# A change to a kernel

A Trainium2 kernel in Tile for eight cores. Each change is traced through the code before it is run; then its result is given, and at the end why.

## The inputs

From the reference program:

~~~python
kernel_name = 'mk_conv_seq_d2_conv_nchw512_64207e'
def setup_float32(seed: int = 0):
    np.random.seed(seed)
    _w = jnp.asarray
    def _rec_inputs():
        import jax
        import jax.numpy as jnp
        _gk = jax.random.key(0)
        x = -0.0002928 + 1 * jax.random.normal(jax.random.fold_in(_gk, 1), (8, 512, 32, 32), jnp.float32)
        return x
    x = _rec_inputs()
    def _L0_conv_setup():
        import jax, jax.numpy as jnp
        import numpy as np
        GROUPS = 8
        N_HEADS = 8
        EPS = 1e-05
        key = jax.random.key(0)
        ks = jax.random.split(key, 3)
        B, C, H, W = (8, 512, 32, 32)
        x = jax.random.normal(ks[0], (B, C, H, W), dtype=jnp.float32)
        qkv_w = jax.random.normal(ks[1], (3 * C, C), dtype=jnp.float32) * (1.0 / np.sqrt(C))
        proj_w = jax.random.normal(ks[2], (C, C), dtype=jnp.float32) * (1.0 / np.sqrt(C))
        return {'x': x, 'norm_gamma': jnp.ones((C,), jnp.float32), 'norm_beta': jnp.zeros((C,), jnp.float32), 'qkv_w': qkv_w, 'qkv_b': jnp.zeros((3 * C,), jnp.float32), 'proj_w': proj_w, 'proj_b': jnp.zeros((C,), jnp.float32)}
    _L0_conv_all = _L0_conv_setup()
    _L0_conv_in = {k: v for k, v in _L0_conv_all.items() if k in ('norm_gamma', 'norm_beta', 'qkv_w', 'qkv_b', 'proj_w', 'proj_b', )}
    del _L0_conv_all
    def _L1_conv_setup():
        import jax, jax.numpy as jnp
        import numpy as np
        EPS = 1e-05
        GROUPS = 8
        NUM_HEADS = 8
        def _group_norm(x, w, b):
            B, C, H, W = x.shape
            xg = x.reshape(B, GROUPS, -1)
            mean = xg.mean(axis=-1, keepdims=True)
            var = xg.var(axis=-1, keepdims=True)
            xn = ((xg - mean) * jax.lax.rsqrt(var + EPS)).reshape(B, C, H, W)
            return xn * w[None, :, None, None] + b[None, :, None, None]
        key = jax.random.key(0)
        ks = jax.random.split(key, 6)
        C = 512
        s = 1.0 / np.sqrt(C)
        return {'x': jax.random.normal(ks[0], (8, C, 32, 32), dtype=jnp.float32), 'gn_w': jnp.ones((C,), jnp.float32), 'gn_b': jnp.zeros((C,), jnp.float32), 'wq': jax.random.normal(ks[1], (C, C), jnp.float32) * s, 'bq': jnp.zeros((C,), jnp.float32), 'wk': jax.random.normal(ks[2], (C, C), jnp.float32) * s, 'bk': jnp.zeros((C,), jnp.float32), 'wv': jax.random.normal(ks[3], (C, C), jnp.float32) * s, 'bv': jnp.zeros((C,), jnp.float32), 'wp': jax.random.normal(ks[4], (C, C), jnp.float32) * s, 'bp': jnp.zeros((C,), jnp.float32)}
    _L1_conv_all = _L1_conv_setup()
    _L1_conv_in = {k: v for k, v in _L1_conv_all.items() if k in ('gn_w', 'gn_b', 'wq', 'bq', 'wk', 'bk', 'wv', 'bv', 'wp', 'bp', )}
    del _L1_conv_all
    return {
        "x": x,
        "L0_conv_norm_gamma": _L0_conv_in["norm_gamma"],
        "L0_conv_norm_beta": _L0_conv_in["norm_beta"],
        "L0_conv_qkv_w": _L0_conv_in["qkv_w"],
        "L0_conv_qkv_b": _L0_conv_in["qkv_b"],
        "L0_conv_proj_w": _L0_conv_in["proj_w"],
        "L0_conv_proj_b": _L0_conv_in["proj_b"],
        "L1_conv_gn_w": _L1_conv_in["gn_w"],
        "L1_conv_gn_b": _L1_conv_in["gn_b"],
        "L1_conv_wq": _L1_conv_in["wq"],
        "L1_conv_bq": _L1_conv_in["bq"],
        "L1_conv_wk": _L1_conv_in["wk"],
        "L1_conv_bk": _L1_conv_in["bk"],
        "L1_conv_wv": _L1_conv_in["wv"],
        "L1_conv_bv": _L1_conv_in["bv"],
        "L1_conv_wp": _L1_conv_in["wp"],
        "L1_conv_bp": _L1_conv_in["bp"],
    }
def setup_inputs():
    return {k: jnp.asarray(v).astype(jnp.bfloat16) for k, v in setup_float32(0).items()}
~~~

## The kernel

This version passes the check below.

~~~python
from contextlib import ExitStack
import concourse.bass as bass
from concourse import mybir
from concourse.masks import make_identity
from concourse.libnrt import PhysicalAddress, get_dma_mask_from_physical, logical_to_physical_core_id
BF = mybir.dt.bfloat16
F32 = mybir.dt.float32
I32 = mybir.dt.int32
ACT = mybir.ActivationFunctionType
ALU = mybir.AluOpType
AX = mybir.AxisListType
ET = mybir.EngineType
P = 128
C = 512
S = 1024
KT = 4
NP = 4
HD = 64
EPS = 1e-5
SCALE = 0.125
LAG = 6
EBUFS = 14
def input_shard_spec():
    return {"x": (("core_a", "core_b", "hbm"), None, None, None)}
def kernel(tc, ins, outs):
    nc = tc.nc
    out = outs[0].rearrange("b c h w -> b c (h w)")
    x_dram = ins["x"].rearrange("b c h w -> (b c) (h w)")
    with ExitStack() as ctx:
        const = ctx.enter_context(tc.sbuf_pool(name="const", bufs=1))
        big = ctx.enter_context(tc.sbuf_pool(name="big", bufs=1))
        act = ctx.enter_context(tc.sbuf_pool(name="act", bufs=1))
        epool = ctx.enter_context(tc.sbuf_pool(name="epool", bufs=14))
        small = ctx.enter_context(tc.sbuf_pool(name="small", bufs=2))
        ps_s = ctx.enter_context(tc.psum_pool(name="ps_s", bufs=2))
        ps_o = ctx.enter_context(tc.psum_pool(name="ps_o", bufs=2))
        ps_m = ctx.enter_context(tc.psum_pool(name="ps_m", bufs=2))
        ctx.enter_context(tc.manual_schedule(engines={ET.PE}))
        x_sb = big.tile([P, KT, S], BF, name="x_sb")
        for kt in range(KT):
            eng = nc.scalar if kt % 2 else nc.sync
            eng.dma_start(out=x_sb[:, kt, :], in_=x_dram[kt * P:(kt + 1) * P, :])
        ident = const.tile([P, P], BF, name="ident")
        make_identity(nc, ident[:])
        half = const.tile([P, KT], F32, name="half")
        nc.gpsimd.memset(half[:], -0.5)
        names = ((("L0_conv_norm_gamma", 4), ("L0_conv_norm_beta", 4), ("L0_conv_qkv_b", 8), ("L0_conv_proj_b", 4)),
                 (("L1_conv_gn_w", 4), ("L1_conv_gn_b", 4), ("L1_conv_bq", 4), ("L1_conv_bk", 4), ("L1_conv_bp", 4)))
        rows, vb = [], []
        for i, bias in enumerate((ins["L0_conv_qkv_b"][2 * C:3 * C], ins["L1_conv_bv"])):
            rw = const.tile([20, P], BF, name=f"rows{i}")
            off = 0
            for name, n in names[i]:
                nc.gpsimd.dma_start(out=rw[off:off + n, :], in_=ins[name][0:n * P].rearrange("(k p) -> k p", p=P))
                off += n
            rows.append(rw)
            t = const.tile([P, C], BF, name=f"vb{i}")
            nc.gpsimd.dma_start(out=t[:], in_=bias.rearrange("(o c) -> o c", o=1).to_broadcast((P, C)))
            vb.append(t)
        wq = [big.tile([P, KT, C], BF, name=f"wq{i}") for i in range(2)]
        wk = [big.tile([P, KT, C], BF, name=f"wk{i}") for i in range(2)]
        wv = [big.tile([P, KT, C], BF, name=f"wv{i}") for i in range(2)]
        wp = [big.tile([P, KT, C], BF, name=f"wp{i}") for i in range(2)]
        W0 = ins["L0_conv_qkv_w"]
        def tload(dst, src):
            nc.sync.dma_start_transpose(out=dst, in_=src[:, :] if not isinstance(src, bass.AP) else src)
        tload(wq[0][:, :, 0:P], W0[0:P, :])
        tload(wk[0][:, :, 0:P], W0[C:C + P, :])
        tload(wv[0][:], W0[2 * C:3 * C, :])
        tload(wq[0][:, :, P:C], W0[P:C, :])
        tload(wk[0][:, :, P:C], W0[C + P:2 * C, :])
        tload(wp[0][:], ins["L0_conv_proj_w"])
        tload(wq[1][:], ins["L1_conv_wq"])
        tload(wk[1][:], ins["L1_conv_wk"])
        tload(wv[1][:], ins["L1_conv_wv"])
        tload(wp[1][:], ins["L1_conv_wp"])
        gmat = const.tile([P, 3, P], F32, name="gmat")
        nc.vector.memset(gmat[:], 0.0)
        for i, wgt in enumerate((1.0 / 64, 0.75 / 64, 1.0 / 65536)):
            for g in range(2):
                nc.vector.memset(gmat[g * 64:g * 64 + 64, i, g * 64:g * 64 + 64], wgt)
        vecs = const.tile([P, 40], F32, name="vecs")
        def load_vecs(i):
            tp = ps_m.tile([P, 512], BF, name="m")
            nc.tensor.transpose(tp[:, 0:20], rows[i][:], ident[0:20, 0:20])
            nc.vector.tensor_copy(vecs[:, i * 20:i * 20 + 20], tp[:, 0:20])
        def keep_warm(n):
            ps = ps_s.tile([P, 2, 512], F32, name="s")
            for i in range(n):
                nc.tensor.matmul(ps[:, i % 2, :], x_sb[:, 0, 0:P], x_sb[:, 0, 0:512], start=True, stop=True, skip_group_check=True)
        gam, bet = [vecs[:, 0:4], vecs[:, 20:24]], [vecs[:, 4:8], vecs[:, 24:28]]
        qb, kb = [vecs[:, 8:12], vecs[:, 28:32]], [vecs[:, 12:16], vecs[:, 32:36]]
        pb = [vecs[:, 16:20], vecs[:, 36:40]]
        recv = big.tile([P, 7, KT, S], BF, name="recv")
        flat = x_sb[:].rearrange("p k s -> p (k s)")
        rflat = recv[:].rearrange("p r k s -> p (r k s)")
        chunks = [(0, 512), (512, 256), (768, 256)]
        ych = {s0: flat[:, KT * s0:KT * (s0 + sl)].rearrange("p (k s) -> p k s", k=KT) for s0, sl in chunks}
        rch = {s0: rflat[:, 7 * KT * s0:7 * KT * (s0 + sl)].rearrange("p (r k s) -> p r k s", r=7, k=KT) for s0, sl in chunks}
        x1 = act.tile([P, KT, S], F32, name="x1")
        recs = const.tile([P, 2, 160], F32, name="recs")
        def finish_norm(li, gp):
            def t(name):
                return small.tile([P, KT], F32, name=name)
            mu, e2, nv, u, ms, y, sc, ym, sh = (t(n) for n in ("mu", "e2", "nv", "u", "ms", "y", "sc", "ym", "sh"))
            nc.vector.tensor_copy(mu[:], gp[:, :, 0])
            nc.vector.tensor_scalar_add(e2[:], gp[:, :, 1], EPS)
            nc.vector.tensor_mul(nv[:], mu[:], mu[:])
            nc.vector.tensor_sub(nv[:], nv[:], e2[:])
            nc.vector.tensor_scalar(u[:], nv[:], -1.0, EPS, ALU.mult, ALU.max)
            nc.gpsimd.tensor_tensor(y[:], u[:], half[:], ALU.pow)
            nc.vector.tensor_mul(ms[:], mu[:], gam[li])
            nc.vector.tensor_mul(sc[:], y[:], gam[li])
            nc.vector.tensor_mul(ym[:], y[:], ms[:])
            nc.vector.tensor_sub(sh[:], bet[li], ym[:])
            return sc, sh
        def apply_norm(xin, sc, sh):
            xn = act.tile([P, KT, S], BF, name="xn")
            for c in range(2):
                cs = slice(c * 512, c * 512 + 512)
                for kt in range(KT):
                    if kt == 3:
                        nc.scalar.activation(xn[:, kt, cs], xin[:, kt, cs], ACT.Identity, bias=sh[:, kt:kt + 1], scale=sc[:, kt:kt + 1])
                    else:
                        nc.vector.tensor_scalar(xn[:, kt, cs], xin[:, kt, cs], sc[:, kt:kt + 1], sh[:, kt:kt + 1], ALU.mult, ALU.add)
            return xn
        def second_moment(st, mv):
            nc.vector.scalar_tensor_tensor(st[:, 1:2], mv[:, 0:1], mv[:, 0:1], mv[:, 1:2], ALU.mult, ALU.add)
        def norm0():
            st = small.tile([P, KT, 2], F32, name="st0")
            bn = small.tile([P, 5, 6], F32, name="bn0")
            acc = small.tile([P, 2, 2], F32, name="acc")
            junk = epool.tile([P, 2, 512], BF, name="e")
            jk = junk[:].rearrange("p a b -> p (a b)")
            def on_dve(kt, pieces, slot):
                for i in range(pieces):
                    nc.vector.bn_stats(bn[:, slot + i, :], x_sb[:, kt, i * 512:i * 512 + 512])
                nc.vector.bn_aggr(st[:, kt, :], bn[:, slot:slot + pieces, :])
                second_moment(st[:, kt, :], st[:, kt, :])
            def on_act(kt, c0, n, i):
                nc.scalar.activation(jk[:, 0:n], x_sb[:, kt, c0:c0 + n], ACT.Identity, accum_out=acc[:, i, 0:1])
                nc.scalar.activation(jk[:, 0:n], x_sb[:, kt, c0:c0 + n], ACT.Square, accum_out=acc[:, i, 1:2])
            on_dve(0, 2, 0)
            on_dve(2, 2, 2)
            on_act(1, 0, S, 0)
            on_dve(3, 1, 4)
            nc.vector.tensor_scalar_mul(st[:, 3, :], st[:, 3, :], 0.5)
            on_act(3, 512, 512, 1)
            nc.vector.tensor_scalar_mul(st[:, 1, :], acc[:, 0, :], 1.0 / S)
            nc.vector.scalar_tensor_tensor(st[:, 3, :], acc[:, 1, :], 1.0 / S, st[:, 3, :], ALU.mult, ALU.add)
            keep_warm(11)
            load_vecs(0)
            gp = ps_m.tile([P, 512], F32, name="m")
            nc.tensor.matmul(gp[:, 0:8], gmat[:, 0, :], st[:].rearrange("p a b -> p (a b)"), start=True, stop=True)
            sc, sh = finish_norm(0, gp[:, 0:8].rearrange("p (k s) -> p k s", k=KT))
            keep_warm(4)
            load_vecs(1)
            keep_warm(4)
            return apply_norm(x_sb, sc, sh)
        bn1 = const.tile([P, KT, 3, 6], F32, name="bn1")
        sum1 = const.tile([P, KT, 2], F32, name="sum1")
        sq1 = const.tile([P, 256], BF, name="sq1")
        def norm1():
            st = small.tile([P, KT, 2], F32, name="st1")
            for kt in range(KT):
                nc.vector.bn_aggr(st[:, kt, :], bn1[:, kt, :, :])
                second_moment(st[:, kt, :], st[:, kt, :])
            gp = ps_m.tile([P, 512], F32, name="m")
            nc.tensor.matmul(gp[:, 0:8], gmat[:, 1, :], st[:].rearrange("p a b -> p (a b)"), start=True, stop=False)
            nc.tensor.matmul(gp[:, 0:8], gmat[:, 2, :], sum1[:].rearrange("p a b -> p (a b)"), start=False, stop=True)
            sc, sh = finish_norm(1, gp[:, 0:8].rearrange("p (k s) -> p k s", k=KT))
            keep_warm(10)
            return apply_norm(x1, sc, sh)
        def layer(li, xn, proj_out, units, chunks):
            q_sb = [act.tile([P, S], BF, name=f"q{p}") for p in range(NP)]
            k_sb = [act.tile([P, S], BF, name=f"k{p}") for p in range(NP)]
            v_sb = act.tile([P, 8, 8, 65], BF, name="v_sb")
            nc.gpsimd.memset(v_sb[:, :, :, 64:65], 1.0)
            o_sb = act.tile([P, 8, C], BF, name="o_sb")
            ot_sb = act.tile([P, KT, S], BF, name="ot_sb")
            groups = []
            clk = {"pe": 0.0, "act": 0.0, "dve": 0.0, "mode": 128}
            misc = [0.0, 0.0]
            ready = {}
            def dve(t, dur):
                clk["dve"] = max(clk["dve"], t) + dur
                return clk["dve"]
            def pe(t, dur, mode=128):
                clk["pe"] = max(clk["pe"], t) + dur + (109 if clk["mode"] != mode else 0)
                clk["mode"] = mode
                return clk["pe"]
            def add(key, mm, evac, t, cols, dur, n=KT):
                groups.append({"key": key, "mm": mm, "evac": evac, "t": t, "cols": cols, "dur": dur, "i": 0, "n": n})
            def addqk(kind, p, c0, cl):
                w, dst, bias = (wk[li], k_sb[p], kb[li]) if kind == "k" else (wq[li], q_sb[p], qb[li])
                def mm(ps, kt):
                    nc.tensor.matmul(ps[:, 0:cl], w[:, kt, p * P:(p + 1) * P], xn[:, kt, c0:c0 + cl], start=kt == 0, stop=kt == KT - 1)
                def evac(ps):
                    nc.vector.tensor_scalar_add(dst[:, c0:c0 + cl], ps[:, 0:cl], bias[:, p:p + 1])
                add((kind, p, c0), mm, evac, 1000.0 * (c0 // 512), cl, 120 + cl * 1.05)
            def addv(p, th):
                def mm(ps, i):
                    t, kt = th * 4 + i // KT, i % KT
                    nc.tensor.matmul(ps[:, i // KT * P:(i // KT + 1) * P], xn[:, kt, t * P:(t + 1) * P], wv[li][:, kt, p * P:(p + 1) * P],
                                     start=i == 0, stop=i == 4 * KT - 1, skip_group_check=True)
                def evac(ps):
                    nc.vector.tensor_tensor(v_sb[:, th * 4:th * 4 + 4, 2 * p:2 * p + 2, 0:64], ps[:].rearrange("p (t h d) -> p t h d", t=4, h=2),
                                            vb[li][:, p * P:(p + 1) * P].rearrange("p (h d) -> p h d", h=2).unsqueeze(1).to_broadcast([P, 4, 2, 64]), ALU.add)
                add(("v", p, th), mm, evac, 1000.0 * th, P, 658, 4 * KT)
            def addproj(ot, s0, sl, t):
                def mm(ps, ct):
                    nc.tensor.matmul(ps[:, 0:sl], wp[li][:, ct, ot * P:(ot + 1) * P], ot_sb[:, ct, s0:s0 + sl], start=ct == 0, stop=ct == KT - 1)
                add(("o", ot, s0), mm, lambda ps: proj_out(ot, s0, sl, ps), t, sl, (65 + sl * 1.3) * (1 if li else 2))
            seen = set()
            for p, s0, sl in units:
                if p not in seen:
                    seen.add(p)
                    addqk("k", p, 0, 512)
                    addqk("q", p, s0, sl)
                    addv(p, 0)
                    addqk("k", p, 512, 512)
                    addv(p, 1)
                else:
                    addqk("q", p, s0, sl)
            steps = [(ui, j) for ui, (p, s0, sl) in enumerate(units) for j in range(8 * sl // 512)]
            nst = len(steps)
            etiles, ops, done_cols, exp_done, pv_done, o_done = {}, {}, {}, {}, {}, {}
            tq = []
            def take_misc(dt, t_done=None):
                return ps_m.tile([P, 512], dt, name="m")
            def group_ready(g):
                return max(g["t"], misc[0]) if g["i"] == 0 else 0.0
            def run_mm(g):
                t0 = group_ready(g)
                if g["i"] == 0:
                    g["ps"] = take_misc(F32)
                    misc.pop(0)
                    misc.append(1e18)
                    g["slot"] = misc
                g["mm"](g["ps"], g["i"])
                end = pe(t0, g["cols"] * 0.514)
                g["i"] += 1
                if g["i"] == g["n"]:
                    g["evac"](g["ps"])
                    end = dve(end + 200, g["dur"])
                    misc[misc.index(1e18)] = end + 100
                    misc.sort()
                    ready[g["key"]] = end + 150
                    groups.remove(g)
            def find(key):
                for g in groups:
                    if g["key"] == key:
                        return g
                return None
            def s_keys(g):
                ui, j = steps[g]
                p, s0, sl = units[ui]
                return ("k", p, j * 512 // sl // 4 * 512), ("q", p, s0)
            def s_ready(g):
                t = 0.0
                for i in (g, g + 1):
                    for key in s_keys(i):
                        if key not in ready:
                            return None
                        t = max(t, ready[key])
                    if i >= EBUFS and i - EBUFS not in pv_done:
                        return None
                if g:
                    t = max(t, exp_done[g - 2] + 150, exp_done[g - 1] + 150 - 380)
                return t
            def s_step(g):
                ui, j = steps[g]
                p, s0, sl = units[ui]
                nt = 512 // sl
                ps = ps_s.tile([P, 2, 512], F32, name="s")
                for i in range(nt):
                    t = j * nt + i
                    for h in range(2):
                        r = slice(h * 64, h * 64 + 64)
                        nc.tensor.matmul(ps[:, h, i * sl:(i + 1) * sl], k_sb[p][r, t * P:(t + 1) * P], q_sb[p][r, s0:s0 + sl], start=i == 0, stop=i == nt - 1, skip_group_check=True)
                end = pe(exp_done[g - 2] + 150 if g > 1 else 0.0, 263, 64)
                e = epool.tile([P, 2, 512], BF, name="e")
                nc.scalar.activation(e[:], ps[:], ACT.Exp, scale=SCALE)
                clk["act"] = exp_done[g] = max(clk["act"], end + 200) + 904
                etiles[g] = e
            def pv_ready(g):
                if g >= nst or g not in exp_done:
                    return None
                ui, j = steps[g]
                p, s0, sl = units[ui]
                t = exp_done[g] + 150
                key = ("v", p, j * 512 // sl // 4)
                if key not in ready:
                    return None
                t = max(t, ready[key])
                if j == 0 and ui:
                    t = max(t, o_done[ui - 1] + 100)
                return t
            def pv_step(g):
                ui, j = steps[g]
                p, s0, sl = units[ui]
                nt = 512 // sl
                nb = sl // P
                t0 = pv_ready(g)
                if j == 0:
                    ops[ui] = [ps_o.tile([P, 512], F32, name="o") for _ in range(2)]
                e = etiles.pop(g)
                last = j == 8 // nt - 1
                for h in range(2):
                    o = ops[ui][h]
                    for i in range(nt):
                        t = j * nt + i
                        for b in range(nb):
                            nc.tensor.matmul(o[:, b * 65:b * 65 + 65], e[:, h, i * sl + b * P:i * sl + (b + 1) * P], v_sb[:, t, 2 * p + h, :], start=t == 0 and b == 0, stop=t == 7, skip_group_check=True)
                    end = pe(t0, 135)
                    if last:
                        ov = o[:, 0:nb * 65].rearrange("p (b d) -> p b d", b=nb)
                        rc = recs[:, li, (ui * 2 + h) * 4:(ui * 2 + h) * 4 + nb]
                        nc.vector.reciprocal(rc, ov[:, :, 64])
                        b0 = s0 // P
                        nc.vector.tensor_tensor(o_sb[:, b0:b0 + nb, (2 * p + h) * 64:(2 * p + h) * 64 + 64], ov[:, :, 0:64], rc.unsqueeze(2).to_broadcast([P, nb, 64]), ALU.mult)
                        o_done[ui] = dve(end + 200, 210 + sl * 0.55)
                pv_done[g] = end
                if last:
                    tq.append(ui)
            def t_ready(ui):
                return max(o_done[ui] + 150, misc[0])
            def transposes(ui):
                p, s0, sl = units[ui]
                nb = sl // P
                t0 = t_ready(ui)
                tp = take_misc(BF)
                for b in range(nb):
                    nc.tensor.transpose(tp[:, b * P:(b + 1) * P], o_sb[:, s0 // P + b, p * P:(p + 1) * P], ident[:])
                nc.vector.tensor_copy(ot_sb[:, p, s0:s0 + sl], tp[:, 0:sl])
                end = dve(pe(t0, nb * 66) + 200, 65 + sl * 0.52)
                misc[0] = end + 100
                misc.sort()
                for (c0, cl) in chunks:
                    ov = min(c0 + cl, s0 + sl) - max(c0, s0)
                    if ov > 0:
                        done_cols[c0] = done_cols.get(c0, 0) + ov
                        if done_cols[c0] == NP * cl:
                            for ot in range(KT):
                                addproj(ot, c0, cl, end + 150)
            sg = pv = 0
            while sg < nst or pv < nst or tq or groups:
                cand = []
                open_g = [g for g in groups if g["i"]]
                urgent = None
                if sg < nst:
                    r = s_ready(sg)
                    if r is not None:
                        cand.append((r, 0, "s"))
                    else:
                        for key in s_keys(sg) + s_keys(sg + 1):
                            urgent = urgent or find(key)
                if tq:
                    cand.append((t_ready(tq[0]), 1, "t"))
                r = pv_ready(pv)
                if r is not None:
                    cand.append((r, 2 if sg - pv > LAG or not groups else 4, "p"))
                elif pv < sg and urgent is None and sg - pv >= LAG:
                    ui, j = steps[pv]
                    p, s0, sl = units[ui]
                    urgent = find(("v", p, j * 512 // sl // 4))
                if groups:
                    g = open_g[0] if open_g else (urgent or groups[0])
                    cand.append((group_ready(g), 3, g))
                now = clk["pe"]
                best = min(cand, key=lambda c: (max(c[0], now), c[1]))
                what = best[2]
                if what == "s":
                    s_step(sg)
                    s_step(sg + 1)
                    sg += 2
                elif what == "t":
                    transposes(tq.pop(0))
                elif what == "p":
                    pv_step(pv)
                    pv += 1
                else:
                    run_mm(what)
        def proj0(ot, s0, sl, ps):
            xs = x1[:, ot, s0:s0 + sl]
            last = s0 == 768
            nc.vector.scalar_tensor_tensor(xs, ps[:, 0:sl], pb[0][:, ot:ot + 1], x_sb[:, ot, s0:s0 + sl], ALU.add, ALU.add,
                                           accum_out=sum1[:, ot, 0:1] if last else None)
            if last:
                nc.scalar.activation(sq1[:], xs, ACT.Square, accum_out=sum1[:, ot, 1:2])
            else:
                for c in range(s0, s0 + sl, 256):
                    nc.vector.bn_stats(bn1[:, ot, c // 256, :], x1[:, ot, c:c + 256])
        units = [(0, 0, 512), (0, 512, 256), (1, 0, 512), (2, 0, 512), (1, 512, 256), (3, 0, 512), (2, 512, 256), (3, 512, 256)]
        units += [(p, 768, 256) for p in range(NP)]
        layer(0, norm0(), proj0, units, chunks)
        groups = [list(range(8))]
        with tc.collective(replica_groups=groups, shared_outs=[recv[:]], sems=8) as cc:
            events = []
            def send(ev, o0, o1, s0, sl):
                yv = ych[s0][:, o0:o1, :]
                for arm in tc.SwitchCoreId([ET.Pool, ET.SP], n=256):
                    lg = arm.logical
                    r = lg % 8
                    node = arm.node_id_4
                    root = logical_to_physical_core_id(lg - r, node)
                    if r == 0:
                        rv = rch[s0][:, :, o0:o1, :]
                        if ev == 0:
                            cc.wait_entry_barrier(synchronizes=[recv[:]])
                        inc = 0
                        for rr in range(1, 8):
                            m = get_dma_mask_from_physical(logical_to_physical_core_id(lg + rr, node), root)
                            inc += bin(m).count("1")
                        nc.sync.dma_start(out=out[0, o0 * P:o1 * P, s0:s0 + sl].rearrange("(n p) s -> p n s", p=P), in_=yv)
                        cc.wait_inc(cc.sems[ev], inc, acquire=[rv])
                        for ot in range(o0, o1):
                            nc.sync.dma_start(out=out[1:8, ot * P:(ot + 1) * P, s0:s0 + sl].rearrange("b p s -> p b s"),
                                              in_=rch[s0][:, :, ot, :])
                    else:
                        pa = PhysicalAddress.from_phys(root, node_id=node)
                        m = get_dma_mask_from_physical(arm.pa.phys, root)
                        cc.remote_dma(rch[s0][:, r - 1, o0:o1, :], yv, remote_sem=cc.sems[ev],
                                      pid=pa.pnc, routing_id=pa.rid, dma_engine_mask=m)
            def proj1(ot, s0, sl, ps):
                nc.vector.scalar_tensor_tensor(ych[s0][:, ot, :], ps[:, 0:sl], pb[1][:, ot:ot + 1], x1[:, ot, s0:s0 + sl], ALU.add, ALU.add)
                n = 1 if s0 == 768 else 2
                if ot % n == n - 1:
                    send(len(events), ot + 1 - n, ot + 1, s0, sl)
                    events.append((ot, s0))
            layer(1, norm1(), proj1, units, chunks)
~~~

## The check

Each version is built for the chip and then run in the instruction-level simulator with its race detector on. The run must end, and the outputs must be finite and agree with the reference within bounds. A version can fail by a data race, a semaphore race, a deadlock, NaN or inf, wrong values, a read of memory that it has not written, or a refusal by the build. The simulator fills memory that was never written with NaN and refuses most reads of bytes that still belong to an earlier tile. Tile gives a tile its slot at its first write; tiles of one tag take their slots in the order in which the code first writes them, while other ready work may be reordered; a deadlock over slots is found when the kernel is built. The race detector takes semaphore waits and drains, with what follows from them, as order. Queue order serves between TensorE's matmuls and transposes, except in the row-tile case below; on another engine it does not order a compute instruction's write after an earlier compute instruction's read, whatever the distance. It also counts as data races, when nothing orders them, two engines on one PSUM bank and 32-partition quadrant, reads included; two matmuls from different row tiles of one tiling mode into one bank and quadrant; and two Pool instructions in which different Q7 cores both read or both write the same 16 partitions, the cores being counted from each operand's start partition. A wait on an engine's compute instruction covers its earlier compute instructions. Most reads of SBUF or PSUM bytes last written under another tensor's name are refused, padding included.

## Change 1, to the kernel above

~~~diff
--- before.py
+++ after.py
@@ -74,9 +74,10 @@
         tload(wk[1][:], ins["L1_conv_wk"])
         tload(wv[1][:], ins["L1_conv_wv"])
         tload(wp[1][:], ins["L1_conv_wp"])
+        chunks = [(0, 512), (512, 256), (768, 128), (896, 128)]
         gmat = const.tile([P, 3, P], F32, name="gmat")
         nc.vector.memset(gmat[:], 0.0)
-        for i, wgt in enumerate((1.0 / 64, 0.75 / 64, 1.0 / 65536)):
+        for i, wgt in enumerate((1.0 / 64, (S - chunks[-1][1]) / S / 64, 1.0 / 65536)):
             for g in range(2):
                 nc.vector.memset(gmat[g * 64:g * 64 + 64, i, g * 64:g * 64 + 64], wgt)
         vecs = const.tile([P, 40], F32, name="vecs")
@@ -94,7 +95,6 @@
         recv = big.tile([P, 7, KT, S], BF, name="recv")
         flat = x_sb[:].rearrange("p k s -> p (k s)")
         rflat = recv[:].rearrange("p r k s -> p (r k s)")
-        chunks = [(0, 512), (512, 256), (768, 256)]
         ych = {s0: flat[:, KT * s0:KT * (s0 + sl)].rearrange("p (k s) -> p k s", k=KT) for s0, sl in chunks}
         rch = {s0: rflat[:, 7 * KT * s0:7 * KT * (s0 + sl)].rearrange("p (r k s) -> p r k s", r=7, k=KT) for s0, sl in chunks}
         x1 = act.tile([P, KT, S], F32, name="x1")
@@ -171,7 +171,7 @@
             sc, sh = finish_norm(1, gp[:, 0:8].rearrange("p (k s) -> p k s", k=KT))
             keep_warm(10)
             return apply_norm(x1, sc, sh)
-        def layer(li, xn, proj_out, units, chunks):
+        def layer(li, xn, proj_out, units, chunks, after_last=None):
             q_sb = [act.tile([P, S], BF, name=f"q{p}") for p in range(NP)]
             k_sb = [act.tile([P, S], BF, name=f"k{p}") for p in range(NP)]
             v_sb = act.tile([P, 8, 8, 65], BF, name="v_sb")
@@ -211,21 +211,26 @@
                 def mm(ps, ct):
                     nc.tensor.matmul(ps[:, 0:sl], wp[li][:, ct, ot * P:(ot + 1) * P], ot_sb[:, ct, s0:s0 + sl], start=ct == 0, stop=ct == KT - 1)
                 add(("o", ot, s0), mm, lambda ps: proj_out(ot, s0, sl, ps), t, sl, (65 + sl * 1.3) * (1 if li else 2))
-            seen = set()
+            def span(s0):
+                return (0, 512) if s0 < 512 else (512, 256) if s0 < 768 else (768, 256)
+            seen, have_q = set(), set()
             for p, s0, sl in units:
+                q0 = span(s0)
+                if p not in seen:
+                    addqk("k", p, 0, 512)
+                if (p, q0) not in have_q:
+                    have_q.add((p, q0))
+                    addqk("q", p, *q0)
                 if p not in seen:
                     seen.add(p)
-                    addqk("k", p, 0, 512)
-                    addqk("q", p, s0, sl)
                     addv(p, 0)
                     addqk("k", p, 512, 512)
                     addv(p, 1)
-                else:
-                    addqk("q", p, s0, sl)
             steps = [(ui, j) for ui, (p, s0, sl) in enumerate(units) for j in range(8 * sl // 512)]
             nst = len(steps)
             etiles, ops, done_cols, exp_done, pv_done, o_done = {}, {}, {}, {}, {}, {}
             tq = []
+            obank = [0.0, 0.0]
             def take_misc(dt, t_done=None):
                 return ps_m.tile([P, 512], dt, name="m")
             def group_ready(g):
@@ -255,7 +260,7 @@
             def s_keys(g):
                 ui, j = steps[g]
                 p, s0, sl = units[ui]
-                return ("k", p, j * 512 // sl // 4 * 512), ("q", p, s0)
+                return ("k", p, j * 512 // sl // 4 * 512), ("q", p, span(s0)[0])
             def s_ready(g):
                 t = 0.0
                 for i in (g, g + 1):
@@ -293,8 +298,8 @@
                 if key not in ready:
                     return None
                 t = max(t, ready[key])
-                if j == 0 and ui:
-                    t = max(t, o_done[ui - 1] + 100)
+                if j == 0:
+                    t = max(t, obank[0] if sl < 512 else obank[1])
                 return t
             def pv_step(g):
                 ui, j = steps[g]
@@ -302,24 +307,36 @@
                 nt = 512 // sl
                 nb = sl // P
                 t0 = pv_ready(g)
+                two = sl == 512
                 if j == 0:
-                    ops[ui] = [ps_o.tile([P, 512], F32, name="o") for _ in range(2)]
+                    ops[ui] = [ps_o.tile([P, 512], F32, name="o") for _ in range(2 if two else 1)]
+                    for _ in ops[ui]:
+                        obank.pop(0)
+                        obank.append(1e18)
                 e = etiles.pop(g)
                 last = j == 8 // nt - 1
                 for h in range(2):
-                    o = ops[ui][h]
+                    o = ops[ui][h if two else 0]
+                    off = 0 if two else h * nb * 65
                     for i in range(nt):
                         t = j * nt + i
                         for b in range(nb):
-                            nc.tensor.matmul(o[:, b * 65:b * 65 + 65], e[:, h, i * sl + b * P:i * sl + (b + 1) * P], v_sb[:, t, 2 * p + h, :], start=t == 0 and b == 0, stop=t == 7, skip_group_check=True)
+                            nc.tensor.matmul(o[:, off + b * 65:off + b * 65 + 65], e[:, h, i * sl + b * P:i * sl + (b + 1) * P], v_sb[:, t, 2 * p + h, :],
+                                             start=t == 0 and b == 0 and (two or h == 0), stop=t == 7, skip_group_check=True)
                     end = pe(t0, 135)
-                    if last:
-                        ov = o[:, 0:nb * 65].rearrange("p (b d) -> p b d", b=nb)
-                        rc = recs[:, li, (ui * 2 + h) * 4:(ui * 2 + h) * 4 + nb]
-                        nc.vector.reciprocal(rc, ov[:, :, 64])
+                    if last and (two or h == 1):
+                        nh = 1 if two else 2
+                        h0 = h + 1 - nh
                         b0 = s0 // P
-                        nc.vector.tensor_tensor(o_sb[:, b0:b0 + nb, (2 * p + h) * 64:(2 * p + h) * 64 + 64], ov[:, :, 0:64], rc.unsqueeze(2).to_broadcast([P, nb, 64]), ALU.mult)
-                        o_done[ui] = dve(end + 200, 210 + sl * 0.55)
+                        rc = recs[:, li, (ui * 2 + h0) * 4:(ui * 2 + h0) * 4 + nh * nb].rearrange("p (h b) -> p h b", h=nh)
+                        ov = o[:, 0:nh * nb * 65].rearrange("p (h b d) -> p h b d", h=nh, b=nb)
+                        c0 = (2 * p + h0) * 64
+                        dst = o_sb[:, b0:b0 + nb, c0:c0 + nh * 64].rearrange("p b (h d) -> p h b d", h=nh)
+                        nc.vector.reciprocal(rc, ov[:, :, :, 64])
+                        nc.vector.tensor_tensor(dst, ov[:, :, :, 0:64], rc.unsqueeze(3).to_broadcast([P, nh, nb, 64]), ALU.mult)
+                        o_done[ui] = dve(end + 200, 210 + nh * nb * 70)
+                        obank[obank.index(1e18)] = o_done[ui] + 100
+                        obank.sort()
                 pv_done[g] = end
                 if last:
                     tq.append(ui)
@@ -379,23 +396,32 @@
                 elif what == "p":
                     pv_step(pv)
                     pv += 1
+                    if pv == nst and after_last:
+                        after_last()
                 else:
                     run_mm(what)
+        late = []
         def proj0(ot, s0, sl, ps):
             xs = x1[:, ot, s0:s0 + sl]
-            last = s0 == 768
+            i = chunks.index((s0, sl))
+            last = i == len(chunks) - 1
             nc.vector.scalar_tensor_tensor(xs, ps[:, 0:sl], pb[0][:, ot:ot + 1], x_sb[:, ot, s0:s0 + sl], ALU.add, ALU.add,
                                            accum_out=sum1[:, ot, 0:1] if last else None)
             if last:
-                nc.scalar.activation(sq1[:], xs, ACT.Square, accum_out=sum1[:, ot, 1:2])
+                nc.scalar.activation(sq1[:, 0:sl], xs, ACT.Square, accum_out=sum1[:, ot, 1:2])
+            elif i == 0:
+                nc.vector.bn_stats(bn1[:, ot, 0, :], xs)
             else:
-                for c in range(s0, s0 + sl, 256):
-                    nc.vector.bn_stats(bn1[:, ot, c // 256, :], x1[:, ot, c:c + 256])
+                late.append((ot, i, xs))
+        def flush_late():
+            for ot, i, xs in late:
+                nc.vector.bn_stats(bn1[:, ot, i, :], xs)
+            del late[:]
         units = [(0, 0, 512), (0, 512, 256), (1, 0, 512), (2, 0, 512), (1, 512, 256), (3, 0, 512), (2, 512, 256), (3, 512, 256)]
-        units += [(p, 768, 256) for p in range(NP)]
-        layer(0, norm0(), proj0, units, chunks)
+        units += [(p, s0, sl) for s0, sl in chunks[2:] for p in range(NP)]
+        layer(0, norm0(), proj0, units, chunks, flush_late)
         groups = [list(range(8))]
-        with tc.collective(replica_groups=groups, shared_outs=[recv[:]], sems=8) as cc:
+        with tc.collective(replica_groups=groups, shared_outs=[recv[:]], sems=10) as cc:
             events = []
             def send(ev, o0, o1, s0, sl):
                 yv = ych[s0][:, o0:o1, :]
@@ -424,7 +450,7 @@
                                       pid=pa.pnc, routing_id=pa.rid, dma_engine_mask=m)
             def proj1(ot, s0, sl, ps):
                 nc.vector.scalar_tensor_tensor(ych[s0][:, ot, :], ps[:, 0:sl], pb[1][:, ot:ot + 1], x1[:, ot, s0:s0 + sl], ALU.add, ALU.add)
-                n = 1 if s0 == 768 else 2
+                n = 1 if s0 == chunks[-1][0] else 2
                 if ot % n == n - 1:
                     send(len(events), ot + 1 - n, ot + 1, s0, sl)
                     events.append((ot, s0))
~~~

### Trace

1. The hunks in order.
 - `chunks` moves up and becomes four pieces, the last two 128 wide. The second `gmat` weight becomes (1024-128)/1024/64.
 - `ych`/`rch` are unchanged in form but now slice by the new chunks.
 - `layer` gains `after_last`. `span` maps columns to q groups, and `have_q` stops repeats.
 - `obank` models the two `ps_o` banks. `s_keys` and `pv_ready` use the new names.
 - `pv_step`: units narrower than 512 put both heads in one `o` bank, and their normalisation becomes one 4-D operation.
 - `after_last()` runs when `pv == nst`.
 - `proj0` writes `bn1` slot 0 at once and defers slots 1 and 2 to `late`. `flush_late` emits them.
 - The units get eight 128-wide entries, `sems` goes from 8 to 10, and `proj1` sends singly only for the last chunk.

2. Statistics weights. Slots 0, 1, 2 hold 512, 256 and 128 columns, 896 together, and `sum1` holds the raw sums of the last 128. The group mean is 0.875/64 times the 896-column mean plus sum/65536, which matches `gmat`. The pieces now have unequal counts; the six words of `bn_stats` per piece must carry the counts for `bn_aggr` to weight them, and the Trainium skill does not say. `sq1[:, 0:sl]` fits in 256.

3. Step indices. 512-wide units have 8 steps (4 units, 32), 256-wide 4 (4 units, 16), 128-wide 2 (8 units, 16): `nst` = 64. For sl = 128, `nt` = 4, and the key `j * 512 // sl // 4 * 512` gives 0 and 512 for j = 0, 1, which are the two k halves. The v key gives 0 and 1. Pairs g, g+1 never cross units. For unit (p, 896), `span` gives (768, 256), whose q group writes columns 768 to 1023. Closed.

4. Shared `o` bank. Does the second head erase the first? With nb = 2 the heads use columns 0–129 and 130–259; with nb = 1, 0–64 and 65–129. `start` is true only at t = 0, b = 0, h = 0. The Trainium skill's PSUM page says that a first matmul clears the bits of the whole bank in the quadrants written, and that later groups on disjoint columns find clear bits and overwrite. Head 1 in step j = 0 comes after that clear, so it overwrites and then accumulates. DVE reads only at `last and h == 1`, after both heads. Closed.

5. Normalisation operands. `ov` is [P, nh, nb, 65], `rc` is broadcast to 64, and `dst` has steps 64, 512, 1: three free dimensions, like the v evacuation. One tensor input is in PSUM. The `recs` offset reaches at most (15*2)*4 + 2 for 128-wide units, inside 160, with ranges disjoint per unit. Closed.

6. `obank`. A 512 unit pops both and sets two values; a narrow unit pops one and sets one. `pv` is in order, so at j = 0 no 1e18 remains. Closed.

7. Events. Chunks 0, 1, 2 give two sends each and chunk 3 gives four: 10, equal to `sems=10`. `ych[768]` covers flat 3072–3583 and `ych[896]` covers 3584–4095, which is the end. Receive regions likewise tile `recv`. `ot` odd sends after `ot-1`, because an open group is always continued first and groups keep list order. Closed.

8. `late`. Who guarantees that every chunk 1 and chunk 2 projection is evacuated before `if pv == nst and after_last: after_last()`? The loop `while sg < nst or pv < nst or tq or groups` allows groups to remain after `pv` reaches 64. An entry appended after that is never emitted, since `flush_late` has one call site. So the emission order decides, and it follows from the printed clock model.

9. Load up to `sg` = 44. Needed by then: eight k (1052 ns each), eight v (1052), four q of 512 (1052), four q of 256 (526): about 23 µs. Scores 44*263 and about 38*270 of pv give 22 µs, and mode switches about 5 µs. PE needs about 50 µs, while ACT needs 44*904 = 40 µs. PE is the bound, so groups stay queued and the lag stays near `LAG`, since pv gets priority 2 only when `sg - pv > LAG`.

10. From 44 to 64. Per pair ACT takes 1808 ns; PE takes 2*533 + 218 = 1284, leaving about 520 ns. The four q groups at 768 (526 each) precede the projections in `groups` and use about four pairs. Some transposes also come in. Chunk 0 projections (four of 1052) and chunk 1 (four of 526) total 6.3 µs, and only about 2 to 3 µs of slack is left for them. So at `sg` = 64 several chunk 0/1 groups remain and `pv` is about 57.

11. The tail. Chunk 2 groups are appended only after unit 11 (steps 54, 55) is transposed, behind the leftovers. From lag 6 a ready group (3) beats pv (4), but when the group waits for `misc[0]`, pv is earlier and is chosen. In layer 0 the modelled DVE time is doubled: chunk 0 1461 against 1052 of PE, chunk 1 796 against 526, chunk 2 462 against 263. Each group therefore leaves a gap of 200 to 400 ns, and one 270 ns pv step goes into it. Transposes of units 12 to 14 take `misc` slots too and lengthen the gaps.

12. Six pv steps remain for about four leftover groups plus four of chunk 2. About one pv per group puts `pv` at 64 before the fourth chunk 2 group is run. Could `exp_done[63]` hold pv back long enough? It comes about 2.2 µs after the last score pair, while the leftovers and chunk 2 need more than 4 µs of modelled DVE time. It does not close the gap.

13. Consequence. `late.append` for some (ot, 2) then follows the only flush, so `bn1[:, ot, 2, :]` gets no writer. `norm1` reads `bn1[:, kt, :, :]`, all three slots. `bn1` is a fresh `const` tile, so these bytes were never written and hold NaN.

14. Weighing. Banks, indices, semaphores and operands close. The deferred statistics rest on the emission order, and the estimate puts the last pv ahead of the last chunk 2 projections. The margin is a few groups and was estimated, not stepped exactly. The forecast is a read of unwritten `bn1` slots in `norm1`, with NaN as its visible form.

Verdict before the run: it reads memory that it has not written, or goes out of bounds (chance of passing: 40 in 100).

### Result

The version read memory that it had not written, or went out of bounds.

~~~text
concourse.bass_interp.WorkerFailure: Worker process crashed during simulation: 1 (exit code 1), 2 (exit code 1), 3 (exit code 1), 4 (exit code 1), 5 (exit code 1), 6 (exit code 1), 7 (exit code 1), 8 (exit code 1)
Worker 1 raised RuntimeError: Attempt to read data for sbuf tensor bn1_177 (id: 26) accessed memory that's partially uninitialized
(The other workers' errors are in this exception's `raised`, and on stderr.)
~~~

## Trying a fix

Steps 8 and 13 found it: `bn1_177` in the message is `bn1`, and the only `flush_late` runs before the last `late.append`. A second flush after `layer(0, ...)` returns covers any remaining entries before `norm1`, whatever order the clock model chooses.

~~~diff
--- before.py
+++ after.py
@@ -421,4 +421,5 @@
         units += [(p, s0, sl) for s0, sl in chunks[2:] for p in range(NP)]
         layer(0, norm0(), proj0, units, chunks, flush_late)
+        flush_late()
         groups = [list(range(8))]
         with tc.collective(replica_groups=groups, shared_outs=[recv[:]], sems=10) as cc:
~~~

`layer` returns only once `groups` is empty, so every (ot, 1) and (ot, 2) entry exists by the second flush, and `del late[:]` prevents repeats. All twelve `bn1` slots are then written before `norm1()` is called. The patch adds no tile or semaphore. The remaining risk is what the crash hid: the weighting of pieces of 512, 256 and 128 columns in `bn_aggr`, and layer 1 with ten send events. Both look consistent, so a pass is likely. Chance of passing: 88 in 100.

The patched version passed the check.

The run confirms that a flush after `layer(0, ...)` supplies every missing write, and that ten send events and the unequal statistics pieces pass the check; it does not show how many entries came late. The patched version was not run on a chip. The patch cures the fault and keeps the early flush, so no part of the change is given up. The start of `norm1()` is another place for the call.

## Why change 1 failed

The rule is the check's: most reads of memory that was never written are refused, this one among them. Before the change `proj0` issued each chunk's `bn_stats` or accumulating instructions within the evacuation itself. The loop ends only when `groups` is empty, so those writes existed before `norm1()` was called, whatever the order.

A chip would be harmed too: the failing program holds no instruction that writes the missing slots, so `bn_aggr` would take whatever bytes lie there (not run).

The trace in hindsight. Steps 8 and 13 decided it, and both hold. Steps 9 to 12 are an estimate of the emission order, not a stepped run; the result settles only that some entry came after the flush, not how many. Step 13's `(ot, 2)` holds: projection groups are run in list order, so if any entry came after the flush, the last chunk 2 entry did. Chunk 1 entries go through `late` too, and the message does not tell whether any of them is missing. Step 14 missed the visible form: the run ended with a refused read of `bn1`, and no NaN was reported. On the doubt of step 2, the patched version keeps pieces of 512, 256 and 128 columns and its outputs stay within the check's bounds; that run does not measure the weighting by itself.

To carry over. When work is deferred to a list and flushed at one event of a greedy emission loop, check that the loop cannot append to the list after that event; otherwise flush again after the loop, before the results are first read.
